# Mixture-of-depths FFN phase: handling of the scratch column for the activation-table warm-up

A Trainium2 kernel in raw Bass, reviewed for correctness before it was run.

## The reference

~~~python
import numpy as np
import jax
import jax.numpy as jnp
def _softmax(x, axis=-1):
    return jax.nn.softmax(x, axis=axis)
def _gelu(x):
    return jax.nn.gelu(x, approximate=True)
def _silu(x):
    return jax.nn.silu(x)
def _sigmoid(x):
    return jax.nn.sigmoid(x)
def _layernorm(x, axis=-1, eps=1e-05):
    m = jnp.mean(x, axis=axis, keepdims=True)
    v = jnp.var(x, axis=axis, keepdims=True)
    return (x - m) / jnp.sqrt(v + eps)
def _scatter_add(tgt, idx, src, axis=0):
    return tgt.at[idx].add(src)
def _segment_sum(src, seg, n):
    return jax.ops.segment_sum(src, seg, n)
kernel_name = 'mk_gnn_ffn_d2_gnn_r16_5592f5'
def setup_inputs(seed: int=0):
    np.random.seed(seed)
    _w = jnp.asarray
    def _rec_inputs():
        import jax
        import jax.numpy as jnp
        _gk = jax.random.key(seed)
        x = -0.0003713 + 1 * jax.random.normal(jax.random.fold_in(_gk, 1), (3125, 256), jnp.float32)
        _s = jax.random.randint(jax.random.fold_in(_gk, 2), (50000,), 0, 3125, jnp.int32)
        _d = jax.random.randint(jax.random.fold_in(_gk, 3), (50000,), 0, 3125, jnp.int32)
        _loop = jnp.arange(3125, dtype=jnp.int32)
        src = jnp.concatenate([_s, _d, _loop])
        dst = jnp.concatenate([_d, _s, _loop])
        _o = jnp.argsort(dst, stable=True)
        src = src[_o]
        dst = dst[_o]
        return (x, src, dst)
    x, src, dst = _rec_inputs()
    def _L0_gnn_setup():
        import jax, jax.numpy as jnp
        import numpy as np
        N = 3125
        E = 50000
        DIN = 256
        DOUT = 64
        H = 4
        NEG_SLOPE = 0.01
        key = jax.random.key(seed)
        k0, k1, k2, k3, k4 = jax.random.split(key, 5)
        h = jax.random.normal(k0, (N, DIN), dtype=jnp.float32)
        src = jax.random.randint(k1, (E,), 0, N)
        dst = jax.random.randint(k2, (E,), 0, N)
        W = jax.random.normal(k3, (H, DOUT, DIN), dtype=jnp.float32) * np.float32(np.sqrt(2.0) * np.sqrt(2.0 / (DIN + DOUT)))
        att = jax.random.normal(k4, (H, 2 * DOUT), dtype=jnp.float32) * np.float32(np.sqrt(2.0) * np.sqrt(2.0 / (2 * DOUT + 1)))
        return {'h': h, 'src': src, 'dst': dst, 'W': W, 'att': att}
    _L0_gnn_all = _L0_gnn_setup()
    _L0_gnn_in = {k: v for k, v in _L0_gnn_all.items() if k in ('W', 'att')}
    del _L0_gnn_all
    def _L0_ffn_setup():
        import jax, jax.numpy as jnp
        import numpy as np
        B, A = (256, 8)
        IN, OUT = (256, 256)
        SH1, SH2 = (256, 128)
        EH1, EH2 = (128, 64)
        E, TOPK = (4, 2)
        def _shared_mlp(x, W1, b1, W2, b2, W3, b3):
            h = jax.nn.relu(x @ W1 + b1)
            h = jax.nn.relu(h @ W2 + b2)
            return h @ W3 + b3
        def _experts_mlp(x, eW1, eb1, eW2, eb2, eW3, eb3):
            h = jax.nn.relu(jnp.einsum('baf,efh->ebah', x, eW1) + eb1[:, None, None, :])
            h = jax.nn.relu(jnp.einsum('ebah,ehg->ebag', h, eW2) + eb2[:, None, None, :])
            o = jnp.einsum('ebag,ego->ebao', h, eW3) + eb3[:, None, None, :]
            return jnp.moveaxis(o, 0, -1)
        key = jax.random.key(seed)
        ks = jax.random.split(key, 16)
        s = 0.05
        return {'x': jax.random.normal(ks[0], (B, A, IN), jnp.float32), 'sW1': jax.random.normal(ks[1], (IN, SH1), jnp.float32) * s, 'sb1': jnp.zeros((SH1,), jnp.float32), 'sW2': jax.random.normal(ks[2], (SH1, SH2), jnp.float32) * s, 'sb2': jnp.zeros((SH2,), jnp.float32), 'sW3': jax.random.normal(ks[3], (SH2, OUT), jnp.float32) * s, 'sb3': jnp.zeros((OUT,), jnp.float32), 'eW1': jax.random.normal(ks[4], (E, IN, EH1), jnp.float32) * s, 'eb1': jnp.zeros((E, EH1), jnp.float32), 'eW2': jax.random.normal(ks[5], (E, EH1, EH2), jnp.float32) * s, 'eb2': jnp.zeros((E, EH2), jnp.float32), 'eW3': jax.random.normal(ks[6], (E, EH2, OUT), jnp.float32) * s, 'eb3': jnp.zeros((E, OUT), jnp.float32), 'gW': jax.random.normal(ks[7], (IN, E), jnp.float32) * s, 'gb': jnp.zeros((E,), jnp.float32)}
    _L0_ffn_all = _L0_ffn_setup()
    _L0_ffn_in = {k: v for k, v in _L0_ffn_all.items() if k in ('sW1', 'sb1', 'sW2', 'sb2', 'sW3', 'sb3', 'eW1', 'eb1', 'eW2', 'eb2', 'eW3', 'eb3', 'gW', 'gb')}
    del _L0_ffn_all
    def _L1_gnn_setup():
        import jax, jax.numpy as jnp
        import numpy as np
        N_NODES = 6250
        F_DIM = 256
        NNZ = 100000
        def _prelu(x, a):
            return jnp.where(x >= 0, x, a * x)
        def _hconv(x, W, b, src, dst, n):
            xt = x @ W
            ones = jnp.ones(src.shape, xt.dtype)
            D = jax.ops.segment_sum(ones, src, num_segments=n)
            B = jax.ops.segment_sum(ones, dst, num_segments=n)
            Dinv = jnp.where(D > 0, 1.0 / D, 0.0)
            Binv = jnp.where(B > 0, 1.0 / B, 0.0)
            m = jax.ops.segment_sum(xt[src], dst, num_segments=n) * Binv[:, None]
            out = jax.ops.segment_sum(m[dst], src, num_segments=n) * Dinv[:, None]
            return out + b
        key = jax.random.key(seed)
        k0, k1, k2, k3 = jax.random.split(key, 4)
        x = jax.random.normal(k0, (N_NODES, F_DIM), dtype=jnp.float32)
        edge_index = jax.random.randint(k1, (2, NNZ), 0, N_NODES, dtype=jnp.int32)
        scale = (2.0 / F_DIM) ** 0.5
        W1 = jax.random.normal(k2, (F_DIM, F_DIM), dtype=jnp.float32) * scale
        W2 = jax.random.normal(k3, (F_DIM, F_DIM), dtype=jnp.float32) * scale
        b1 = jnp.zeros((F_DIM,), jnp.float32)
        b2 = jnp.zeros((F_DIM,), jnp.float32)
        a = jnp.full((1,), 0.25, jnp.float32)
        return {'x': x, 'edge_index': edge_index, 'W1': W1, 'b1': b1, 'W2': W2, 'b2': b2, 'a': a}
    _L1_gnn_all = _L1_gnn_setup()
    _L1_gnn_in = {k: v for k, v in _L1_gnn_all.items() if k in ('W1', 'b1', 'W2', 'b2', 'a')}
    del _L1_gnn_all
    def _L1_ffn_setup():
        import jax, jax.numpy as jnp
        import numpy as np
        B, S, D = (8, 256, 256)
        H = 4 * D
        CAPACITY = 0.5
        key = jax.random.key(seed)
        ks = jax.random.split(key, 6)
        x = jax.random.normal(ks[0], (B, S, D), dtype=jnp.float32)
        attention_mask = jnp.zeros((B, 1, 1, S), dtype=jnp.float32)
        wr = jax.random.normal(ks[1], (D, 1), dtype=jnp.float32) * 0.02
        br = jnp.zeros((1,), dtype=jnp.float32)
        w1 = jax.random.normal(ks[2], (D, H), dtype=jnp.float32) * 0.02
        b1 = jnp.zeros((H,), dtype=jnp.float32)
        w2 = jax.random.normal(ks[3], (H, D), dtype=jnp.float32) * 0.02
        b2 = jnp.zeros((D,), dtype=jnp.float32)
        return {'x': x, 'attention_mask': attention_mask, 'wr': wr, 'br': br, 'w1': w1, 'b1': b1, 'w2': w2, 'b2': b2}
    _L1_ffn_all = _L1_ffn_setup()
    _L1_ffn_in = {k: v for k, v in _L1_ffn_all.items() if k in ('attention_mask', 'wr', 'br', 'w1', 'b1', 'w2', 'b2')}
    del _L1_ffn_all
    return {'x': x, 'src': src, 'dst': dst, 'L0_gnn_W': _L0_gnn_in['W'], 'L0_gnn_att': _L0_gnn_in['att'], 'L0_ffn_sW1': _L0_ffn_in['sW1'], 'L0_ffn_sb1': _L0_ffn_in['sb1'], 'L0_ffn_sW2': _L0_ffn_in['sW2'], 'L0_ffn_sb2': _L0_ffn_in['sb2'], 'L0_ffn_sW3': _L0_ffn_in['sW3'], 'L0_ffn_sb3': _L0_ffn_in['sb3'], 'L0_ffn_eW1': _L0_ffn_in['eW1'], 'L0_ffn_eb1': _L0_ffn_in['eb1'], 'L0_ffn_eW2': _L0_ffn_in['eW2'], 'L0_ffn_eb2': _L0_ffn_in['eb2'], 'L0_ffn_eW3': _L0_ffn_in['eW3'], 'L0_ffn_eb3': _L0_ffn_in['eb3'], 'L0_ffn_gW': _L0_ffn_in['gW'], 'L0_ffn_gb': _L0_ffn_in['gb'], 'L1_gnn_W1': _L1_gnn_in['W1'], 'L1_gnn_b1': _L1_gnn_in['b1'], 'L1_gnn_W2': _L1_gnn_in['W2'], 'L1_gnn_b2': _L1_gnn_in['b2'], 'L1_gnn_a': _L1_gnn_in['a'], 'L1_ffn_attention_mask': _L1_ffn_in['attention_mask'], 'L1_ffn_wr': _L1_ffn_in['wr'], 'L1_ffn_br': _L1_ffn_in['br'], 'L1_ffn_w1': _L1_ffn_in['w1'], 'L1_ffn_b1': _L1_ffn_in['b1'], 'L1_ffn_w2': _L1_ffn_in['w2'], 'L1_ffn_b2': _L1_ffn_in['b2']}
def reference(x, src, dst, L0_gnn_W, L0_gnn_att, L0_ffn_sW1, L0_ffn_sb1, L0_ffn_sW2, L0_ffn_sb2, L0_ffn_sW3, L0_ffn_sb3, L0_ffn_eW1, L0_ffn_eb1, L0_ffn_eW2, L0_ffn_eb2, L0_ffn_eW3, L0_ffn_eb3, L0_ffn_gW, L0_ffn_gb, L1_gnn_W1, L1_gnn_b1, L1_gnn_W2, L1_gnn_b2, L1_gnn_a, L1_ffn_attention_mask, L1_ffn_wr, L1_ffn_br, L1_ffn_w1, L1_ffn_b1, L1_ffn_w2, L1_ffn_b2):
    import jax
    import jax.numpy as jnp
    def _L0_gnn_ref(h, src, dst, W, att):
        import jax, jax.numpy as jnp
        import numpy as np
        N = 3125
        E = 50000
        DIN = 256
        DOUT = 64
        H = 4
        NEG_SLOPE = 0.01
        z = jnp.einsum('ni,hoi->hno', h, W)
        a_src, a_dst = (att[:, :DOUT], att[:, DOUT:])
        e_src = jnp.einsum('hno,ho->hn', z, a_src)
        e_dst = jnp.einsum('hno,ho->hn', z, a_dst)
        e = e_src[:, src] + e_dst[:, dst]
        e = jnp.where(e > 0, e, NEG_SLOPE * e)
        def per_head(e_h, z_h):
            m = jax.ops.segment_max(e_h, dst, num_segments=N)
            m = jnp.where(jnp.isfinite(m), m, 0.0)
            ex = jnp.exp(e_h - m[dst])
            den = jax.ops.segment_sum(ex, dst, num_segments=N)
            alpha = ex / jnp.maximum(den[dst], jnp.float32(1e-16))
            return jax.ops.segment_sum(alpha[:, None] * z_h[src], dst, num_segments=N)
        out = jax.vmap(per_head)(e, z)
        return jnp.transpose(out, (1, 0, 2)).reshape(N, H * DOUT)
    def _L0_ffn_ref(x, sW1, sb1, sW2, sb2, sW3, sb3, eW1, eb1, eW2, eb2, eW3, eb3, gW, gb):
        import jax, jax.numpy as jnp
        import numpy as np
        B, A = (256, 8)
        IN, OUT = (256, 256)
        SH1, SH2 = (256, 128)
        EH1, EH2 = (128, 64)
        E, TOPK = (4, 2)
        def _shared_mlp(x, W1, b1, W2, b2, W3, b3):
            h = jax.nn.relu(x @ W1 + b1)
            h = jax.nn.relu(h @ W2 + b2)
            return h @ W3 + b3
        def _experts_mlp(x, eW1, eb1, eW2, eb2, eW3, eb3):
            h = jax.nn.relu(jnp.einsum('baf,efh->ebah', x, eW1) + eb1[:, None, None, :])
            h = jax.nn.relu(jnp.einsum('ebah,ehg->ebag', h, eW2) + eb2[:, None, None, :])
            o = jnp.einsum('ebag,ego->ebao', h, eW3) + eb3[:, None, None, :]
            return jnp.moveaxis(o, 0, -1)
        all_out = _experts_mlp(x, eW1, eb1, eW2, eb2, eW3, eb3)
        shared = _shared_mlp(x, sW1, sb1, sW2, sb2, sW3, sb3)
        gates = jax.nn.softmax(x @ gW + gb, axis=-1)
        topv, topi = jax.lax.top_k(gates, TOPK)
        topw = jax.nn.softmax(topv, axis=-1)
        sel = jnp.take_along_axis(all_out, topi[:, :, None, :], axis=-1)
        gated = jnp.sum(sel * topw[:, :, None, :], axis=-1)
        return shared + gated
    def _L1_gnn_ref(x, edge_index, W1, b1, W2, b2, a):
        import jax, jax.numpy as jnp
        import numpy as np
        N_NODES = 6250
        F_DIM = 256
        NNZ = 100000
        def _prelu(x, a):
            return jnp.where(x >= 0, x, a * x)
        def _hconv(x, W, b, src, dst, n):
            xt = x @ W
            ones = jnp.ones(src.shape, xt.dtype)
            D = jax.ops.segment_sum(ones, src, num_segments=n)
            B = jax.ops.segment_sum(ones, dst, num_segments=n)
            Dinv = jnp.where(D > 0, 1.0 / D, 0.0)
            Binv = jnp.where(B > 0, 1.0 / B, 0.0)
            m = jax.ops.segment_sum(xt[src], dst, num_segments=n) * Binv[:, None]
            out = jax.ops.segment_sum(m[dst], src, num_segments=n) * Dinv[:, None]
            return out + b
        src, dst = (edge_index[0], edge_index[1])
        n = x.shape[0]
        h = _prelu(_hconv(x, W1, b1, src, dst, n), a)
        h = _hconv(h, W2, b2, src, dst, n) + x
        return _prelu(h, a)
    def _L1_ffn_ref(x, attention_mask, wr, br, w1, b1, w2, b2):
        import jax, jax.numpy as jnp
        import numpy as np
        B, S, D = (8, 256, 256)
        H = 4 * D
        CAPACITY = 0.5
        b, s, d = x.shape
        weights = (jnp.einsum('bsd,do->bso', x, wr) + br)[..., 0]
        k = max(1, int(CAPACITY * s))
        kk = k - 1 if k > 1 else 1
        _, idx = jax.lax.top_k(weights, k)
        sel_idx = idx[:, :kk]
        sel = jnp.take_along_axis(x, sel_idx[:, :, None], axis=1)
        h = jax.nn.gelu(jnp.einsum('bkd,dh->bkh', sel, w1) + b1)
        y = jnp.einsum('bkh,hd->bkd', h, w2) + b2
        w_sel = jnp.take_along_axis(weights, sel_idx, axis=1)
        y = y * w_sel[..., None]
        batch_idx = jnp.arange(b)[:, None]
        processed = jnp.zeros_like(x).at[batch_idx, sel_idx].set(y)
        return processed + x
    edge_index = jnp.stack([src, dst])
    x = x + _L0_gnn_ref(_layernorm(x, axis=-1), src, dst, L0_gnn_W, L0_gnn_att)
    x = x + _L0_ffn_ref(_layernorm(x, axis=-1)[None], L0_ffn_sW1, L0_ffn_sb1, L0_ffn_sW2, L0_ffn_sb2, L0_ffn_sW3, L0_ffn_sb3, L0_ffn_eW1, L0_ffn_eb1, L0_ffn_eW2, L0_ffn_eb2, L0_ffn_eW3, L0_ffn_eb3, L0_ffn_gW, L0_ffn_gb)[0]
    x = x + _L1_gnn_ref(_layernorm(x, axis=-1), edge_index, L1_gnn_W1, L1_gnn_b1, L1_gnn_W2, L1_gnn_b2, L1_gnn_a)
    x = x + _L1_ffn_ref(_layernorm(x, axis=-1)[None], L1_ffn_attention_mask, L1_ffn_wr, L1_ffn_br, L1_ffn_w1, L1_ffn_b1, L1_ffn_w2, L1_ffn_b2)[0]
    return x
_drawn_inputs = setup_inputs
def setup_inputs(seed=0):
    import zlib
    import numpy as np
    out = dict(_drawn_inputs(seed))
    spreads = {'L0_ffn_sb1': (0.0, 0.522),
     'L0_ffn_sb2': (0.0, 0.1),
     'L0_ffn_sb3': (0.0, 0.1),
     'L0_ffn_eb1': (0.0, 0.8),
     'L0_ffn_eb2': (0.0, 0.606),
     'L0_ffn_eb3': (0.0, 0.1),
     'L0_ffn_gb': (0.0, 0.518),
     'L1_gnn_b1': (0.0, 0.1),
     'L1_gnn_b2': (0.0, 0.1),
     'L1_ffn_b1': (0.0, 0.8),
     'L1_ffn_b2': (0.0, 0.8)}
    factors = {'L1_ffn_wr': 7.147, 'L1_ffn_w1': 8.0, 'L1_ffn_w2': 8.0}
    for name, (base, spread) in spreads.items():
        noise = np.random.default_rng([zlib.crc32(name.encode()), seed]).standard_normal(out[name].shape)
        drawn = base * np.exp(spread * noise) if base else spread * noise
        out[name] = jnp.asarray(drawn.astype(out[name].dtype))
    for name, factor in factors.items():
        out[name] = (out[name] * factor).astype(out[name].dtype)
    return out
~~~

## The kernel before

This version failed with a data race:

~~~text
RaceCondition: Single-core race (core 0)
WRITE(f_warm) without proper synchronization with prior op WRITE(f_warm) which is DVE instruction #1661, but this WRITE is only synchronized with DVE instructions through #1660.
Prior Instruction I-32105 : DVE Memset out=[dt.float32@f_warm_set:[[1, 125], [1, 1]]] mode=Const constant=0 
Current Instruction I-32410 : ACT Activation out=[dt.float32@f_warm_set:[[1, 125], [1, 1]]] in=[dt.float32@x_eps_set:[[1, 125], [1, 1]], 0, 1, 0] func=ActivationFunctionType.Gelu_apprx_tanh 
~~~

Parts that the change does not touch are left out, as marked.

~~~python
import concourse.bass as bass
from concourse import mybir
from contextlib import ExitStack, contextmanager
import itertools
FP32 = mybir.dt.float32
BF16 = mybir.dt.bfloat16
FP32R = mybir.dt.float32r
I32 = mybir.dt.int32
ALU = mybir.AluOpType
ACT = mybir.ActivationFunctionType
AXX = mybir.AxisListType.X
N = 3125
P = 125
T = N // P
U = 5
F = 256
KF = F // 128
HEADS = 4
DH = F // HEADS
E = 103125
ROW = E // P
G = U
NG = N // G
SEG = 32
WIN = 256
NSEG = WIN // SEG
SROWS = 3224
KROW = 832
KROWS = 124
KSEG = KROW // SEG
KWIDE = KROW + WIN - SEG
PAD_DST = 5120
EPS = 1e-5
BIG = 1e30
BANKS = [(0, 1), (2, 3), (4,)]
QB = U * P
HI_MASK = -4096
# ... lines 38 to 40 left out
WP = W3 + 1
ARENA = T * HEADS * 2 * WP
HIDDEN = 1024
WIDE = 30.0
MASK_SCALE = 2.0 ** 80
SPLIT = ((0, 112), (112, P))
TOPK = N // 2 - 1
BITS = 4
NQ = 2 ** BITS
NR = 32 // BITS
XR = F + 4
RB = 3
CSPLIT = ((0, 112), (112, P))
# ... lines 54 to 56 left out
def scope(nc, k=None):
    with ExitStack() as ctx:
        own = ExitStack()
        sems = []
        def sb(name, shape, dt):
            return ctx.enter_context(nc.sbuf_tensor(name, shape, dt))
        def pb(name, shape, dt):
            return ctx.enter_context(nc.psum_tensor(name, shape, dt))
        def sem(name):
            sems.append(own.enter_context(nc.semaphore(name)))
# ... lines 67 to 135 left out
def edges_and_projection_phase(k):
    nc = k.nc
    v, a, t_, g = nc.vector, nc.scalar, nc.tensor, nc.gpsimd
    NB = 2 * U
    LAST = E - (KROWS - 1) * KROW
    KSPLIT = ((0, 112), (112, KROWS))
    with scope(nc, k) as (sb, pb, sem):
        X = k.X
        zs = k.arena[:, :].bitcast(FP32).rearrange("p (t s) -> p t s", t=T)[:, :, 0:HEADS * D1]
        HT = sb("hT_batch", [128, 2, KF, QB], FP32)
# ... lines 146 to 201 left out
        HEAD = KSEG + 1
        NDC, WAC = NB * HEAD, KF * 2 * HEADS
# ... lines 204 to 533 left out
HB = [(0, 1, 2), (3, 4)]
PAIR = [0, 1, 2, 0, 1]
BACK = [2, 2, 5, 3, 3]
TQ = 4
TR_AFTER = [(0, 1), (2,), (3, 4), (5,), (6,)]
NTB = (T + TQ - 1) // TQ
# ... lines 540 to 923 left out
def gat_attend_phase(k, name, planes):
    nc = k.nc
    v, a, t_ = nc.vector, nc.scalar, nc.tensor
    TT = T * len(planes)
    RC, R1, R2 = 2, 3, 2
    NC = (N + 511) // 512
    NR = (T + 6) // 7
# ... lines 931 to 1107 left out
GROUPS = ((0, 4), (4, 4), (8, 4), (12, 4), (16, 4), (20, 5))
RING = 3
SLOTS = 13
EARLY = 2
# ... lines 1112 to 1128 left out
LAST_DATA = U - 2
# ... lines 1130 to 1140 left out
def gat_separable_phase(k):
    nc = k.nc
    v, a, t_ = nc.vector, nc.scalar, nc.tensor
    NM = len(GROUPS)
    BANK = ((0, 1, 2, 3, 4), (5, 6, 7, 3, 4))
    ORDER = (3, 4, 0, 1, 2)
    SHARED, OWN = (3, 4), (0, 1, 2)
    WHOLE = 2
    WHOLE_HEADS = (0, 1)
    W0, WN = GROUPS[WHOLE]
    SETS = U * HEADS
# ... lines 1152 to 1341 left out
HALF = (QB + 1) // 2
HALVES = [(0, HALF), (HALF, QB - HALF)]
def column(ap):
    return ap.rearrange("(p a) -> p a", a=1)
def moe_phase(k):
# ... lines 1347 to 1351 left out
    PAIRS = EX // 2
    KNOWN = (slice(0, LAST_DATA * U), slice((LAST_DATA + 1) * U, T))
    FO = 2 * (1 + NB1 + PAIRS + 1)
    E1 = EX + 1
    GR = 4 * E1
    with scope(nc, k) as (sb, pb, sem):
        H = sb("h_moe", [P, U, F], FP32)
        HT = sb("hT_moe", [128, KF, QB], FP32)
        st = sb("bn_st_m", [P, U, 6], FP32)
        mv = sb("bn_mv_m", [P, U, 2], FP32)
        MV = k.MV
        std = sb("std_m", [P, T], FP32)
        rstd = sb("rstd_m", [P, T], FP32)
        eps = sb("eps_m", [P, 1], FP32)
        warm = sb("warm_m", [P, 1], FP32)
        w1 = sb("moe_w1", [128, KF, NB1, 128], FP32)
        w2p = sb("moe_w2p", [128, EX, 128], FP32)
# ... lines 1369 to 1419 left out
        with nc.Block() as block:
# ... lines 1421 to 1616 left out
            def _(act):
# ... lines 1618 to 1678 left out
                layers(U - 1, True)
                a.activation(warm[:, :], eps[:, :], ACT.Sqrt)
                for u in range(U):
                    hi_row(U - 2, u)
# ... lines 1683 to 1810 left out
SURE = TOPK - QB - (TOPK - QB) % P
SURE_T = T - U
NTS = SURE // P
NT = NTS + (TOPK - SURE + P - 1) // P
BIGP = 2000000.0
LOWEST = -3.4e38
SCAN = 16
# ... lines 1818 to 1946 left out
def convolutions_phase(k, name, counts, countsT, later):
    nc = k.nc
    v, a, t_ = nc.vector, nc.scalar, nc.tensor
    X = k.X
    NS = U * len(counts)
    TB = NS * U
    NB = 4 * U
    RF = 5
    STEPS = [counts, countsT, counts, countsT]
    LAST = ((0, 1, 2), (3, 4)) if len(counts) == 1 else (tuple(range(U)),)
    COLS = ((0, 3 * P + 1), (3 * P, QB))
    TAKE = ((0, 3 * P), (3 * P, QB))
    Q_LAST = 4 * U - 1
    COUNTS_AT = ((0, 20), (0, 24), (1, 5), (1, 10), (1, 15), (1, 20)) if len(counts) == 1 else ()
    with scope(nc, later) as (sb, pb, sem):
        pa, ring, rstd, c_in = k.pa, k.ring, k.rstd, k.c_in
        pb_ = sb(name + "parts_b", [P, T, X2], FP32R)
        ROWS = [pa, pb_, pa, pb_]
# ... lines 1965 to 1982 left out
        W = sb(name + "w", [128, 2, KF, F], FP32)
# ... lines 1984 to 2298 left out
                    if n == 1:
                        dve.wait_ge(wide_done, TB * U + RB * U)
                        row_degrees()
                    with dve.Fori(0, U) as i:
                        dve.wait_ge(hi_done, U * n + U + i)
                        if n % 2 == 0:
                            sums_out(n, i)
                            products_out(n, i)
                        else:
                            means_out(n, i)
                            rows_out(n, i)
                dve.wait_ge(hi_done, 4 * U)
                choice_start(v, s1)
                for i in range(U - 1):
                    residual(i)
                    if i == U - 2:
                        weights(i - 1)
                        rest(i - 1)
                    means_out(3, i)
                    rows_out(3, i)
                    v.nop().then_inc(x_done, 1)
                    if 0 < i < U - 2:
                        weights(i - 1)
                        rest(i - 1)
                weights(U - 2)
                v.tensor_copy(s1.wcol[:, :], k.stat[:, 0:SURE_T, 2])
                v.drain()
                for r in range(NR):
                    choice_round(dve, v, k, s1, r)
                dve.wait_ge(wide_done, TB * (Q_LAST + len(LAST)) + RB * U)
                choice_places(dve, v, k, s1, k.early_pos, k.early_ids)
                dve.wait_ge(resid_done, 1)
                for some in LAST:
                    means_out(3, U - 1, some)
            @block.scalar
            def _(act):
                def last_root():
                    act.wait_ge(eps_set, 1)
                    a.activation(std[:, (U - 1) * U:T], k.MV[:, (U - 1) * U:T, 1], ACT.Sqrt, bias=eps[:, 0:1])
                    a.drain().then_inc(std_done, 1)
                act.sem_inc(wide_done, RB * U)
                act.sem_inc(wide_used, RF)
                def hi(n, i):
                    act.wait_ge(top_done, U * (n + 1) + i + 1)
                    a.activation(ROWS[(n + 1) % 2][:, bass.ds(i * U, U), F:2 * F], tmp[:, :, :], ACT.Copy).then_inc(hi_done, 1)
                def widen(n, i, before):
                    q = U * n + i
                    for s in range(NS):
                        for w in range(U):
                            t = s * U + w
                            if t in before:
                                before[t]()
                            if w == 0:
                                act.wait_ge(c_in[s % U], 32 * (len(counts) * q + s // U + 1))
                            act.wait_ge(wide_used, TB * q + t + 1)
                            tile = ring[:, bass.ds((i * NS + (NS * U * n + s)) % RB, 1), w, :].rearrange("p a d -> p (a d)")
                            if n == 0:
                                a.activation(wide[:, t % RF, :], tile, ACT.Copy,
                                             accum_out=row_sums[:, bass.ds(i, 1), s, w:w + 1].rearrange("p a c -> p (a c)")).then_inc(wide_done, 1)
                            else:
                                a.activation(wide[:, t % RF, :], tile, ACT.Copy).then_inc(wide_done, 1)
                def roots(i):
                    act.wait_ge(x_done, i + 1)
                    a.activation(std[:, i * U:(i + 1) * U], k.MV[:, i * U:(i + 1) * U, 1], ACT.Sqrt, bias=eps[:, 0:1])
                    a.drain().then_inc(root_done, 1)
                for n in range(3):
                    if n == 0:
                        widen(0, 0, {U - 1: last_root, 2 * U + 2: lambda: hi(-1, U - 1)})
                    else:
                        widen(n, 0, {3 * U + 2: lambda: hi(n - 1, U - 1)})
                    with act.Fori(1, U) as i:
                        widen(n, i, {3 * U + 2: lambda: hi(n, i - 1)})
                widen(3, 0, {3 * U + 2: lambda: hi(2, U - 1)})
                for i in range(1, U - 1):
                    widen(3, i, {3 * U + 2: lambda: roots(i - 1)})
                for part, some in enumerate(LAST):
                    c0, c1 = some[0] * P, (some[-1] + 1) * P
                    for t in range(TB):
                        s = t // U
                        if part == 0 and t == 3 * U + 4:
                            roots(U - 2)
                        if t % U == 0:
                            act.wait_ge(c_in[s % U], 32 * (len(counts) * (Q_LAST + part) + s // U + 1))
                        act.wait_ge(wide_used, TB * (Q_LAST + part) + t + 1)
                        a.activation(wide[:, t % RF, c0:c1], ring[:, (NS * (Q_LAST + part) + s) % RB, t % U, c0:c1], ACT.Copy).then_inc(wide_done, 1)
def ffn_phase(k):
    nc = k.nc
    v, a, t_ = nc.vector, nc.scalar, nc.tensor
    X, wr = k.X, k.args
    HB8 = HIDDEN // 128
    TAIL = TOPK - (NT - 1) * P
    GROUP = ((0, 3), (3, NTS - 3), (NTS, 3), (NTS + 3, NT - NTS - 3))
    NGR = len(GROUP)
    EARLY_GROUPS = 2
    ROWS = [P] * (NT - 1) + [TAIL]
    L = U - 1
    last = slice(L * U, T)
    def cols(g):
        t0, n = GROUP[g]
        return sum(ROWS[t0:t0 + n])
    def banks(g):
        t0, n = GROUP[g]
        return [list(range(s, min(s + 2, n))) for s in range(0, n, 2)]
    BANKN = [len(banks(g)) for g in range(NGR)]
    with scope(nc) as (sb, pb, sem):
        H = sb("f_h", [P, NT, F], FP32)
        late = sb("f_rows_in", [P, NT - NTS, XR], FP32)
        HT = sb("f_hT", [128, 2, KF, QB], FP32)
        w1, b1 = k.ffn_w1, k.ffn_b1
        w2 = sb("f_w2", [128, HB8, F], FP32)
        b2 = sb("f_b2", [P, F], FP32)
        A = sb("f_a", [128, HB8, QB], FP32)
        std = sb("f_std", [P, T], FP32)
        st = sb("f_bn_st", [P, U, 6], FP32)
        mv = sb("f_bn_mv", [P, U, 2], FP32)
        warm = sb("f_warm", [P, 1], FP32)
        rest = sb("f_rest", [P, 2 * U, F], FP32)
        junk, tmp = rest[:, 0:U, :], rest[:, U:2 * U, :]
        full = k.last_rows
        keep = sb("f_keep", [P, SURE_T], FP32)
        lowest = sb("f_lowest", [P, SURE_T], FP32)
        pos = sb("f_pos", [P, T], FP32)
        ids = sb("f_ids", [P, NT - NTS], I32)
        s = Choice(sb, sem, "f_", T, TOPK - SURE, NT - NTS)
        ps_t = pb("f_ps_t", [128, 2, 512], FP32)
        ps_f = pb("f_ps_f", [128, 2, 512], FP32)
        ps_o = pb("f_ps_o", [128, 2, 2, 512], FP32)
        spare = ps_o[0:P, 0, 1, F:512]
        s.put_sums(spare[:, 0:NR * NQ], spare[:, NR * NQ:NR * NQ + 4 * T], spare[:, NR * NQ + 4 * T:NR * NQ + 4 * T + 2 * (NT - NTS)])
        std_done, x_done, wt_done = sem("f_std_done"), sem("f_x_done"), sem("f_wt_done")
        x_stored, w_in, b_in = sem("f_x_stored"), sem("f_w_in"), sem("f_b_in")
        rows_in = [*k.early_in, sem("f_rows_in2"), sem("f_rows_in3")]
        rest_done, rest_stored = sem("f_rest_done"), sem("f_rest_stored")
        h_ready, t_ready, ht_ready = sem("f_h_ready"), sem("f_t_ready"), sem("f_ht_ready")
        f_done, f_out, o_done, o_free = sem("f_done"), sem("f_out"), sem("f_o_done"), sem("f_o_free")
        y_done, y_stored = sem("f_y_done"), sem("f_y_stored")
        def rows(c):
            return k.early_rows[0:ROWS[c], c, :] if c < NTS else late[0:ROWS[c], c - NTS, :]
        def row_ids(c):
            return k.early_ids[0:ROWS[c], c:c + 1] if c < NTS else ids[0:ROWS[c], c - NTS:c - NTS + 1]
        with nc.Block() as block:
            @block.sync
            def _(sp):
                sp.dma_start(b2[:, :], wr["L1_ffn_b2"].unsqueeze(0).to_broadcast([P, F])).then_inc(b_in, 16)
                sp.dma_start(w2[:, :, :], wr["L1_ffn_w2"].rearrange("(q i) o -> i q o", i=128)).then_inc(w_in, 16)
                sp.wait_ge(x_done, 1)
                for lo_, hi_ in SPLIT:
                    sp.dma_start(rows_of_block(k.x_dram, L)[lo_:hi_, :, 0:F], X[lo_:hi_, last, :]).then_inc(x_stored, 16)
                sp.wait_ge(wt_done, 1)
                sp.dma_start(rows_of_block(k.x_dram, L)[:, :, F:XR], k.stat[:, last, :]).then_inc(x_stored, 16)
                sp.wait_ge(rest_done, 1)
                for lo_, hi_ in SPLIT:
                    sp.dma_start(k.out.rearrange("(t p) f -> p t f", p=P)[lo_:hi_, (L - 1) * U:T, :], rest[lo_:hi_, :, :]).then_inc(rest_stored, 16)
                sp.wait_ge(x_stored, 48)
                sp.wait_ge(rest_stored, 32)
                sp.wait_ge(y_stored, 16 * NT)
            @block.gpsimd
            def _(pool):
                g_ = nc.gpsimd
                clear_past(k, pool)
                pool.wait_ge(s.ids_done, 1)
                pool.wait_ge(x_stored, 48)
                for g in range(EARLY_GROUPS, NGR):
                    t0, n = GROUP[g]
                    for c in range(t0, t0 + n):
                        g_.indirect_dma_start(out=rows(c), out_offset=None, in_=k.x_dram,
                                              in_offset=bass.IndirectOffsetOnAxis(ap=row_ids(c), axis=0)).then_inc(rows_in[g], 16)
                pool.wait_ge(rest_stored, 32)
                for c in range(NT):
                    pool.wait_ge(y_done, c + 1)
                    g_.indirect_dma_start(out=k.out, out_offset=bass.IndirectOffsetOnAxis(ap=row_ids(c), axis=0),
                                          in_=rows(c)[:, 0:F], in_offset=None).then_inc(y_stored, 16)
            @block.vector
            def _(dve):
                def normalize(g):
                    t0, n = GROUP[g]
                    dve.wait_ge(rows_in[g], 16 * n)
                    for c in range(t0, t0 + n):
                        x = rows(c)
                        v.tensor_scalar(H[0:ROWS[c], c, :], x[:, 0:F], x[:, F:F + 1], x[:, F + 1:F + 2], ALU.subtract, ALU.mult).then_inc(h_ready, 1)
                    v.drain()
                    for c in range(t0, t0 + n):
                        x = rows(c)
                        v.tensor_tensor(out=x[:, 0:F], in0=x[:, 0:F], in1=H[0:ROWS[c], c, :], op=ALU.add)
                    v.drain()
                def results(g):
                    t0, n = GROUP[g]
                    for b, tiles in enumerate(banks(g)):
                        dve.wait_ge(o_done, sum(BANKN[0:g]) + b + 1)
                        for i, u in enumerate(tiles):
                            c = t0 + u
                            m = ROWS[c]
                            v.tensor_tensor(out=H[0:m, c, :], in0=ps_o[0:m, g % 2, b, i * F:(i + 1) * F], in1=b2[0:m, :], op=ALU.add)
                        v.drain().then_inc(o_free, 1)
                        for u in tiles:
                            c = t0 + u
                            x = rows(c)
                            v.scalar_tensor_tensor(out=x[:, 0:F], in0=H[0:ROWS[c], c, :], scalar=x[:, F + 2:F + 3], in1=x[:, 0:F],
                                                   op0=ALU.mult, op1=ALU.add)
                        v.drain().then_inc(y_done, len(tiles))
                v.memset(warm[:, :], 0.0)
                choice_start(v, s)
                v.tensor_scalar(keep[:, :], k.early_pos[:, :], SURE - 0.5, None, ALU.is_gt)
                v.tensor_scalar(lowest[:, :], k.early_pos[:, :], SURE - 0.5, LOWEST, ALU.is_lt, ALU.mult)
                v.tensor_scalar(tmp[:, :, :], full, 0.0, k.slope[:, 0:1], ALU.min, ALU.mult)
                v.drain()
                v.tensor_tensor(out=keep[:, :], in0=k.stat[:, 0:SURE_T, 2], in1=keep[:, :], op=ALU.mult)
                v.scalar_tensor_tensor(out=full, in0=full, scalar=0.0, in1=tmp[:, :, :], op0=ALU.max, op1=ALU.add)
                v.drain()
                v.tensor_tensor(out=s.wcol[:, 0:SURE_T], in0=keep[:, :], in1=lowest[:, :], op=ALU.add)
                normalize(0)
                v.tensor_tensor(out=X[:, last, :], in0=X[:, last, :], in1=full, op=ALU.add)
                v.drain()
                for u in range(U):
                    v.bn_stats(out=st[:, u, :], in_=X[:, L * U + u, :])
                v.drain()
                for u in range(U):
                    v.bn_aggr(out=mv[:, u, :], in_=st[:, u, :])
                v.drain()
                v.tensor_copy(k.MV[:, last, :], mv[:, :, :])
                v.drain().then_inc(x_done, 1)
                normalize(1)
                row_weights(dve, std_done, 1, v, k, std, L, junk)
                v.tensor_copy(s.wcol[:, last], k.stat[:, last, 2])
                v.drain().then_inc(wt_done, 1)
                for r in range(NR):
                    choice_round(dve, v, k, s, r)
                choice_places(dve, v, k, s, pos, ids)
                dve.wait_ge(b_in, 16)
                results(0)
                rest_rows(v, k, L - 1, rest[:, 0:U, :])
                normalize(2)
                rest_rows(v, k, L, rest[:, U:2 * U, :])
                v.nop().then_inc(rest_done, 1)
                normalize(3)
                for g in range(1, NGR):
                    results(g)
            @block.scalar
            def _(act):
                a.activation(warm[:, :], k.eps[:, :], ACT.Gelu_apprx_tanh)
                def copies(g):
                    t0, n = GROUP[g]
                    for b, tiles in enumerate(banks(g)):
                        act.wait_ge(t_ready, sum(BANKN[0:g]) + b + 1)
                        for i, u in enumerate(tiles):
                            m = ROWS[t0 + u]
                            done = a.activation(HT[:, g % 2, :, u * P:u * P + m],
                                                ps_t[:, b, i * KF * P:(i + 1) * KF * P].rearrange("p (q c) -> p q c", c=P)[:, :, 0:m], ACT.Copy)
                        done.then_inc(ht_ready, 1)
                def hidden(g):
                    n = cols(g)
                    for o in range(HB8):
                        m = HB8 * g + o
                        act.wait_ge(f_done, m + 1)
                        a.activation(A[:, o, 0:n], ps_f[:, m % 2, 0:n], ACT.Gelu_apprx_tanh, bias=b1[:, o:o + 1]).then_inc(f_out, 1)
                copies(0)
                for g in range(NGR):
                    hidden(g)
                    if g == 0:
                        act.wait_ge(x_done, 1)
                        a.activation(std[:, last], k.MV[:, last, 1], ACT.Sqrt, bias=k.eps[:, 0:1])
                        a.drain().then_inc(std_done, 1)
                    if g + 1 < NGR:
                        copies(g + 1)
                        act.wait_ge(o_done, sum(BANKN[0:g + 1]))
            @block.tensor
            def _(pe):
                def transposes(g):
                    t0, n = GROUP[g]
                    for b, tiles in enumerate(banks(g)):
                        if g:
                            pe.wait_ge(ht_ready, sum(BANKN[0:g]))
                        for i, u in enumerate(tiles):
                            c = t0 + u
                            m = ROWS[c]
                            pe.wait_ge(h_ready, c + 1)
                            for q in range(KF):
                                done = t_.transpose(ps_t[:, b, (i * KF + q) * P:(i * KF + q) * P + m],
                                                    H[0:m, c, q * 128:(q + 1) * 128], k.ident[0:m, 0:m])
                        done.then_inc(t_ready, 1)
                def hidden(g, after={}):
                    pe.wait_ge(ht_ready, sum(BANKN[0:g + 1]))
                    n = cols(g)
                    for o in range(HB8):
                        m = HB8 * g + o
                        if m > 1:
                            pe.wait_ge(f_out, m - 1)
                        for q in range(KF):
                            done = t_.matmul(ps_f[:, m % 2, 0:n], w1[:, q, o * 128:(o + 1) * 128], HT[:, g % 2, q, 0:n],
                                             start=(q == 0), stop=(q == KF - 1))
                        done.then_inc(f_done, 1)
                        if o in after:
                            after[o]()
                def results(g, after={}):
                    t0, n = GROUP[g]
                    pe.wait_ge(f_out, HB8 * (g + 1))
                    for b, tiles in enumerate(banks(g)):
                        if g > 1:
                            pe.wait_ge(o_free, sum(BANKN[0:g - 2]) + min(b + 1, BANKN[g - 2]))
                        for i, u in enumerate(tiles):
                            m = ROWS[t0 + u]
                            for o in range(HB8):
                                done = t_.matmul(ps_o[0:m, g % 2, b, i * F:(i + 1) * F], A[:, o, u * P:u * P + m], w2[:, o, :],
                                                 start=(o == 0), stop=(o == HB8 - 1))
                            if u == tiles[-1]:
                                done.then_inc(o_done, 1)
                            if u in after:
                                after[u]()
                def count(r):
                    return lambda: choice_counts(pe, t_, k, s, r)
                transposes(0)
                hidden(0)
                transposes(1)
                pe.wait_ge(w_in, 16)
                results(0, {0: count(0), 1: count(1), 2: count(2)})
                hidden(1, {0: count(3), 2: count(4), 3: count(5), 5: count(6), 6: count(7), 7: lambda: choice_masks(pe, t_, k, s)})
                results(1, {1: lambda: choice_ids(pe, t_, s)})
                for g in range(EARLY_GROUPS, NGR):
                    transposes(g)
                    hidden(g)
                    results(g)
def enter_branch(nc):
    for engine in (nc.sync, nc.gpsimd, nc.vector, nc.scalar, nc.tensor):
        engine.nop()
def program(nc, **args):
    k = Env()
    k.nc = nc
    k.past, k.past_sems = ExitStack(), []
    (k.x, k.src, k.dst, k.L0_gnn_W, k.L0_gnn_att) = (args[n] for n in ("x", "src", "dst", "L0_gnn_W", "L0_gnn_att"))
    k.args = args
    k.out = args["out"]
    def dram(name, shape, dt):
        return nc.dram_tensor(name, shape, dt, kind="Internal").ap()
    k.z_dram = dram("z_dram", [T, P, HEADS, D1], FP32)
    k.es_dram = dram("es_dram", [T, HEADS, P], FP32)
    k.ed_dram = dram("ed_dram", [HEADS, T, P], FP32)
    k.key_win = dram("key_win", [SROWS, WIN], FP32)
    k.rows_dram = dram("rows_dram", [2, HEADS, T, P], FP32)
    k.x_dram = dram("x_dram", [N, XR], FP32)
    k.counts = dram("counts", [N, N], BF16)
    k.countsT = dram("countsT", [N, N], BF16)
    k.counts_low = dram("counts_low", [N, N], BF16)
    k.countsT_low = dram("countsT_low", [N, N], BF16)
    with scope(nc) as (sb, pb, sem):
        k.win_in, k.more_in = sem("win_in"), sem("more_in")
        k.blk_stored, k.ed_first = sem("blk_stored"), sem("ed_first")
        k.tr_stored, k.mask_done, k.kinds_done = sem("tr_stored"), sem("mask_done"), sem("kinds_done")
        k.ident = sb("ident", [128, 128], FP32)
        k.ident_bf = sb("ident_bf", [128, 128], BF16)
        k.ones = sb("ones", [128, 128], FP32)
        k.iota_row = sb("iota_row", [128, P], BF16)
        k.es = sb("es", [P, T, HEADS], FP32)
        k.ed = sb("ed", [P, T, HEADS], FP32)
        k.mx = sb("mx", [P, T, HEADS], FP32)
        k.base = sb("base_seg", [P, U], FP32)
        k.rounds = sb("rounds", [1, 1], I32)
        k.cut_mem = sb("cut_mem", [128, 2 * U * F], BF16)
        k.cutG = k.cut_mem[:, 0:4 * NG].rearrange("q (a g e c) -> q a g e c", g=U, e=2, c=2)
        k.rowG, k.colG = k.cutG[:, :, :, 0, :], k.cutG[:, :, :, 1, :]
        k.MV = sb("row_stats", [P, T, 2], FP32)
        k.dst_sums = sb("dst_sums", [P, T, 2], FP32)
        k.top = sb("es_top", [P, HEADS], FP32)
        k.es_mask = sb("es_mask", [P, T, HEADS], FP32)
        k.dst_exp = sb("dst_exp", [P, T, HEADS, 2], FP32)
        k.num_mem = sb("head_sums", [P, HEADS * U * D1], FP32)
        k.num = k.num_mem[:, :].rearrange("p (h u c) -> p h u c", h=HEADS, u=U)
        k.den = sb("head_shares", [P, HEADS, U, 1], FP32)
        k.x_mem = sb("X", [128, T, F], FP32)
        k.X = k.x_mem[0:P]
        with nc.sbuf_tensor("iota_mem", [128, GROUPS[2][1] * HEADS * WP], BF16) as k.iota_mem, nc.sbuf_tensor("arena", [P, ARENA], BF16) as k.arena:
            k.iota_rep = k.iota_mem[:, 0:2 * U * P * 2].rearrange("p (g r c) -> p g r c", g=2 * U, c=2)
            setup_phase(k)
            edges_and_projection_phase(k)
            rounds = nc.values_load(k.rounds[0:1, 0:1], min_val=1, max_val=(SROWS * SEG) // WIN)
            with nc.sbuf_tensor("ed_rows", [P, HEADS, QB], FP32) as k.ed_b, nc.sbuf_tensor("blk", [P, T * QB + 1], BF16) as blk_mem, \
                    nc.sbuf_tensor("kinds_mem", [128, T * QB + 2 * N + 1], BF16) as k.kinds_all:
                k.kinds_mem = k.kinds_all[0:P]
                k.blk = blk_mem[:, 0:T * QB].rearrange("p (t d) -> p t d", t=T)
                count_phase(k)
                with nc.If_cmp(rounds.val, 2, "IS_GE"):
                    enter_branch(nc)
                    clear_past_phase(k)
                    clear_low_phase(k)
                    with nc.Fori(1, rounds) as r:
                        more_windows_phase(k, r)
                        more_counts_phase(k)
                    transpose_counts_phase(k, "th_", k.counts, k.countsT, True, 0)
                    transpose_counts_phase(k, "tl_", k.counts_low, k.countsT_low, False, 1)
                    k.acc = blk_mem[:, :].bitcast(FP32)[:, 0:HEADS * T * D1].rearrange("p (h t c) -> p h t c", h=HEADS, t=T)
                    gat_attend_phase(k, "two_", [k.counts, k.counts_low])
                    gat_finish_phase(k)
                with nc.Else():
                    enter_branch(nc)
                    gat_separable_phase(k)
                nc.end_all_ifs()
        k.pa = sb("parts_a", [P, T, X2], FP32R)
        k.ring_mem = sb("ring", [P, RB * U * QB + 1], BF16)
        k.ring = k.ring_mem[:, 0:RB * U * QB].rearrange("p (a t d) -> p a t d", a=RB, t=U)
        k.rstd = sb("conv_rstd", [P, T], FP32)
        k.c_in = [sem(f"c_in{s}") for s in range(U)]
        moe_phase(k)
# ... lines 2700 to 2732 left out
_INS = ['x', 'src', 'dst', 'L0_gnn_W', 'L0_gnn_att', 'L0_ffn_sW1', 'L0_ffn_sb1', 'L0_ffn_sW2', 'L0_ffn_sb2', 'L0_ffn_sW3',
# ... lines 2734 to 2736 left out
def kernel(**inputs):
# ... lines 2738 to 2743 left out
    for name in _INS:
        a = _np.ascontiguousarray(inputs[name])
        arrays[f"in_{name}_dram"] = a
        args[name] = nc.dram_tensor(f"in_{name}_dram", a.shape, _mybir.dt.from_np(a.dtype), kind="ExternalInput").ap()
    args["out"] = nc.dram_tensor("out_0_dram", (3125, 256), _mybir.dt.float32, kind="ExternalOutput").ap()
# ... lines 2749 to 2752 left out
~~~

## The change

The last feed-forward phase opens its ScalarE stream with a dummy Gelu, so that the activation table is loaded while the first rows are still being normalized and transposed. The dummy takes its input from the epsilon column that the program already holds and writes a one-column scratch tensor that nothing reads. The change makes ScalarE the only engine that touches that scratch column, so the warm-up needs no semaphore and the VectorE stream starts directly with the choice set-up.

~~~diff
--- before.py
+++ after.py
@@ -2495,9 +2495,8 @@
                             x = rows(c)
                             v.scalar_tensor_tensor(out=x[:, 0:F], in0=H[0:ROWS[c], c, :], scalar=x[:, F + 2:F + 3], in1=x[:, 0:F],
                                                    op0=ALU.mult, op1=ALU.add)
                         v.drain().then_inc(y_done, len(tiles))
-                v.memset(warm[:, :], 0.0)
                 choice_start(v, s)
                 v.tensor_scalar(keep[:, :], k.early_pos[:, :], SURE - 0.5, None, ALU.is_gt)
                 v.tensor_scalar(lowest[:, :], k.early_pos[:, :], SURE - 0.5, LOWEST, ALU.is_lt, ALU.mult)
                 v.tensor_scalar(tmp[:, :, :], full, 0.0, k.slope[:, 0:1], ALU.min, ALU.mult)
~~~

## The check

The check is the build for the chip, then a run in the instruction-level simulator with its race detector on. The run must end, and the outputs must be finite and agree with the reference within bounds. The ways it can end:

A. it passes
B. a data race: two accesses to the same memory (SBUF, PSUM or DRAM) that nothing orders, a PSUM bank conflict among them
C. a semaphore race: a wait that different increments can meet, or an increment or clear that is not ordered with a wait and can change what the wait sees
D. deadlock or hang: instructions wait on each other for ever, whether the build finds the cycle, the simulator stops, or the run times out
E. NaN or inf turns up in an output or on the way
F. wrong values: finite, but they differ from the reference by more than the check allows
G. a read of memory that was never written or still holds another tile's data, or an access out of bounds
H. the build refuses the kernel: no space, an operand or instruction that the hardware rules do not allow, or a check of the builder such as low-precision accumulation
I. the chip stops the program with an error

## The review, before the run

**The scratch column `warm`.** The reported conflict was between `v.memset(warm[:, :], 0.0)` on VectorE and `a.activation(warm[:, :], k.eps[:, :], ACT.Gelu_apprx_tanh)` on ScalarE. Both stood first in their streams, and no semaphore joined them. With the memset gone, the visible phase has one access to `warm`, the activation's write. It covers all 125 partitions of the single column. The activation reads `k.eps`, not `warm`, so the memset supplied no needed value, and no read of unwritten bytes appears.

**Older users of the same bytes.** The earlier message says that the activation was synchronized with VectorE through #1660, and the memset was #1661. On entry to the block ScalarE was therefore already ordered behind everything VectorE had done before it. The old memset wrote the same bytes without a complaint, so no DMA from an earlier phase was pending on them from VectorE's side. The allocation does not move.

**The source `k.eps`.** No visible line of this phase writes it. It is the bias of the later `ACT.Sqrt`, so it must already hold EPS. Its set-up lies in an omitted part, but a VectorE write before #1661 is already ordered at the block entry. Gelu of 1e-5 is finite.

**Lost ordering.** The memset had no `then_inc`, so no semaphore count changes. `choice_start(v, s)` now comes first on VectorE, behind the same block entry. Nothing visible depended on the memset as a spacer between two VectorE instructions.

**Sizes.** TOPK is 1561, SURE is 875, NTS is 7, NT is 13 and TAIL is 61. The groups hold 3, 4, 3 and 3 tiles, two banks each, with 375, 500, 375 and 311 columns. All fit QB of 625 and a 512-column bank.

**Progress.**
- `normalize(0)` gives `h_ready` 3, `transposes(0)` gives `t_ready` 2, and `copies(0)` gives `ht_ready` 2. `hidden(0)` on both engines brings `f_out` to 8.
- ScalarE then waits for `x_done`, which VectorE raises before `normalize(1)` and `row_weights`, so `std_done` arrives and there is no cycle.
- PE's `results(0)` raises `o_done` to 2 with counts 0 to 2 interleaved. ScalarE's wait before `hidden(1)` asks for exactly 2.
- `x_stored` reaches 32 plus 16, matching both waits for 48. `rest_stored` reaches 32. `y_done` rises by tiles to 13.

**Reuse of buffers.** `A` is rewritten only after `o_done` for the previous group. `HT[:, g % 2]` is rewritten two groups later, after ScalarE has consumed every `f_done` of the group that read it. `ps_f` alternates under `f_out >= m - 1`. `ps_t` is guarded by `ht_ready`, and `ps_o` from group 2 on by `o_free`. `H` is overwritten in `results` only after `o_done`, which follows the transposes that read it. The scatter to `k.out` waits for `rest_stored`, then for `y_done` of each tile.

**Least trusted place.** `spare = ps_o[0:P, 0, 1, F:512]` shares a bank with tile 2 of group 0. The counts need 128 + 100 + 12 = 240 of its 256 columns, so bytes are disjoint. However, PE can go from `count(1)` straight into tile 2's matmuls while VectorE reads that count from the same bank. The Trainium skill's PSUM page says that such overlap in one bank and quadrant collides even at disjoint columns. The inner waits of `choice_counts` are not shown, so this stays open. The change does not touch it, but the previous run stopped before reaching it. Accumulation is safe: tile 2's eight matmuls run consecutively, and `count(2)` starts only after the last of them.

**Numerics.** `warm` feeds nothing, so the change alters no output value. The earlier run did not reach the output comparison, which leaves a small risk of wrong values.

A 0.89, B 0.05, C 0.01, D 0.01, E 0.005, F 0.02, G 0.005, H 0.005, I 0.005

Forecast: A

## The result

The version failed with a data race.

~~~text
PsumBankConflict: PSUM bank conflict (core 0): DVE READ(f_ps_o) and the earlier PE WRITE(f_ps_o) both use PSUM bank 5, partitions 0-31, and nothing orders them: the earlier instruction is PE instruction #11125 and engine DVE is only synchronized with PE instructions through #11117. Two engines may not access one 2048-byte PSUM bank within the same 32-partition quadrant at the same time, reads included and whether or not their bytes overlap (here partitions 0-124 on PE and 0-124 on DVE): the bank is one single-ported RAM per partition and the hardware does not arbitrate. On trn2 the NEFF runs to completion and NRT reports TRAINIUM_NC_ERROR_TYPE_PSUM_COLLISION (NRT_EXEC_COMPLETED_WITH_ERR, code 1004), a colliding read can return corrupted data and a colliding Activation or DVE write is mostly dropped; measured for every pairing of a PE write, an Activation read or write and a DVE read or write in one block, clean across quadrants and across banks. Order the two with a semaphore wait, or put them on different banks. (neuron-cc's scheduler fences such pairs, in a pass concourse does not run; Tile serializes the accesses to each PSUM bank.)
Prior Instruction I-32578 :  PE Matmult out=[dt.float32@f_ps_o_set+512:[[2048, 125], [1, 256]]] in=[dt.float32@f_w2_set+1792:[[2048, 128], [1, 256]], dt.float32@f_a_set+4625:[[5000, 128], [1, 125]]] start_tensor_calc=False stop_tensor_calc=True tile_size=(128, 128) tile_position=(0, 0)  update:S[f_o_done]++1
Current Instruction I-32192 : DVE TensorScalarPtr wait:S[f_sum_psum]>=2 out=[dt.float32@f_ind_set:[[15, 125], [1, 15]], dt.float32@f_found_set+1:[[8, 125], [1, 1]]] in=[dt.float32@f_ps_o_set+784:[[2048, 125], [1, 15]], 686, 0] op0=AluOpType.is_ge reverse0=False op1=AluOpType.add reverse1=False apply_transpose=False is_tensor_scalar_addr=False is_scalar_tensor_tensor=False is_tensor_tensor_scan=False negate_second_output=False 
~~~

## The repair

A later version passed the same check. Against the failing version:

~~~diff
--- before.py
+++ after.py
@@ -2417,19 +2417,19 @@
         full = k.last_rows
         keep = sb("f_keep", [P, SURE_T], FP32)
         lowest = sb("f_lowest", [P, SURE_T], FP32)
         pos = sb("f_pos", [P, T], FP32)
         ids = sb("f_ids", [P, NT - NTS], I32)
         s = Choice(sb, sem, "f_", T, TOPK - SURE, NT - NTS)
         ps_t = pb("f_ps_t", [128, 2, 512], FP32)
         ps_f = pb("f_ps_f", [128, 2, 512], FP32)
         ps_o = pb("f_ps_o", [128, 2, 2, 512], FP32)
-        spare = ps_o[0:P, 0, 1, F:512]
+        spare = ps_t[0:P, 1, :]
         s.put_sums(spare[:, 0:NR * NQ], spare[:, NR * NQ:NR * NQ + 4 * T], spare[:, NR * NQ + 4 * T:NR * NQ + 4 * T + 2 * (NT - NTS)])
         std_done, x_done, wt_done = sem("f_std_done"), sem("f_x_done"), sem("f_wt_done")
         x_stored, w_in, b_in = sem("f_x_stored"), sem("f_w_in"), sem("f_b_in")
         rows_in = [*k.early_in, sem("f_rows_in2"), sem("f_rows_in3")]
         rest_done, rest_stored = sem("f_rest_done"), sem("f_rest_stored")
         h_ready, t_ready, ht_ready = sem("f_h_ready"), sem("f_t_ready"), sem("f_ht_ready")
         f_done, f_out, o_done, o_free = sem("f_done"), sem("f_out"), sem("f_o_done"), sem("f_o_free")
         y_done, y_stored = sem("f_y_done"), sem("f_y_stored")
         def rows(c):
@@ -2603,18 +2603,19 @@
                                 done.then_inc(o_done, 1)
                             if u in after:
                                 after[u]()
                 def count(r):
                     return lambda: choice_counts(pe, t_, k, s, r)
                 transposes(0)
                 hidden(0)
                 transposes(1)
                 pe.wait_ge(w_in, 16)
+                pe.wait_ge(ht_ready, sum(BANKN[0:EARLY_GROUPS]))
                 results(0, {0: count(0), 1: count(1), 2: count(2)})
                 hidden(1, {0: count(3), 2: count(4), 3: count(5), 5: count(6), 6: count(7), 7: lambda: choice_masks(pe, t_, k, s)})
                 results(1, {1: lambda: choice_ids(pe, t_, s)})
                 for g in range(EARLY_GROUPS, NGR):
                     transposes(g)
                     hidden(g)
                     results(g)
 def enter_branch(nc):
     for engine in (nc.sync, nc.gpsimd, nc.vector, nc.scalar, nc.tensor):
~~~

## Which parts matter

Each of these was run through the same check:

- only the part of the repair at lines 2426 to 2426 (from `spare = ps_o[0:P, 0, 1, F:512]`) of the failing version: failed with a data race ("PsumBankConflict: PSUM bank conflict (core 0): PE WRITE(f_ps_t) and the earlier Activation READ(f_ps_t) both use PSUM bank 1, partitions 0-31, and nothing orders them: the earlier instruction is Activation instruction #1850 and engine PE is only synchronized with Activation instructions through #1846. Two engines may not access one 2048-byte PSUM bank within the same 32-partition quadrant at the same time, reads included and whether or not their bytes overlap (here partitions 0-127 on Activation and 0-124 on PE): the bank is one single-ported RAM per par")
- only the part of the repair at lines 2612 to 2612 (from `results(0, {0: count(0), 1: count(1), 2: count(2)})`) of the failing version: failed with a data race, as before

## Why

**The fault.** Two uses of one PSUM bank meet here. `ps_o` is `[128, 2, 2, 512]` in FP32, so each last dimension fills one bank. In `results(0)`, tile `u = 2` is the only tile of bank index `b = 1` and writes columns 0 to 255 of `ps_o[.., 0, 1, ..]`. The line `spare = ps_o[0:P, 0, 1, F:512]` puts the choice sums in columns 256 to 511 of that bank. The bytes are disjoint; the bank and its quadrants are shared.

PE's order follows from `results(0, {0: count(0), 1: count(1), 2: count(2)})`: tile 0, `count(0)`, tile 1, `count(1)`, tile 2, `count(2)`. Tiles 0 and 1 lie in the other bank. VectorE reads the second count while PE is free to start tile 2. The only wait at the head of the bank loop is under `if g > 1:`, so group 0 has none.

The message fits this pair:

- The PE output offset 512 is column 0 of that bank. `f_w2_set+1792` is 7 × 256, so `o = 7`. `f_a_set+4625` is 7 × 625 + 250, so `u = 2`. It is tile 2's last matmul, and it raises `f_o_done`.
- The VectorE input offset 784 is 768 + 16, the second group of `NQ` = 16 sums in `spare`. Its wait is `S[f_sum_psum]>=2`.
- PE #11125 against #11117 is a gap of eight, the number of matmuls of tile 2. VectorE's wait therefore reaches the instruction just before them, if each matmul takes one number.

The removed memset is unrelated to this conflict. The conflicting lines were already there; the earlier run stopped at `f_warm`, which this run no longer reports.

**The repair.** `spare = ps_t[0:P, 1, :]` moves the sums to the second bank of the transposes, so tile 2 and the sums no longer share a bank. That removes the reported pair.

The new bank has another user. `copies(1)` on ScalarE reads it for the second bank of group 1's tiles. PE's wait for `f_out` in `results(0)` covers only the Gelus of group 0, and `copies(1)` comes after those in ScalarE's order. The added `pe.wait_ge(ht_ready, sum(BANKN[0:EARLY_GROUPS]))` waits for 4, which means both copies are finished before `count(0)` writes the bank.

The runs of parts decide that both lines are needed. The new bank alone failed on PE `WRITE(f_ps_t)` against Activation `READ(f_ps_t)` in bank 1. The wait alone failed as before. Together they passed.

This is a cure: one line separates the two uses, and the other orders the use it newly creates. Later transposes into the second `ps_t` bank wait for `h_ready` from `normalize(2)`, which VectorE issues after `choice_places`.

**Not settled.** The bodies of `choice_counts` and `choice_round` are not shown, so their own waits are known only through the message.

## On a chip

It can do harm on a chip: by the Trainium skill's PSUM page, a TensorE write and a VectorE read that overlap in time in one bank and quadrant raise `PSUM_COLLISION`, end with status 1004, and can give the reader wrong data even at disjoint columns. Here the reader compares the choice counts, so a corrupted read could change which rows are chosen; no run shown was made on a chip.

## The review in hindsight

The review found the place and the mechanism, then chose another letter. It wrote that "PE can go from `count(1)` straight into tile 2's matmuls while VectorE reads that count from the same bank", and cited the rule on disjoint columns. The step that went wrong is the weighing: "The inner waits of `choice_counts` are not shown, so this stays open. The change does not touch it". B then received 0.05.

Two visible things argued for a much higher chance. In `results`, the wait before a bank's matmuls stands under `if g > 1:`, so nothing in the shown code holds tile 2 of group 0 until VectorE has read the sums of `count(1)`. The review's line that `ps_o` is guarded "from group 2 on by `o_free`" is true, and it leaves group 0 without a shown guard. Protection could come from a wait after the matmul of `count(1)`, at the end of `choice_counts`. Such a wait would stall PE for VectorE's read, whereas the `after` tables interleave counts with tiles.

That the change does not touch the place was no reassurance, because the earlier run had stopped at an earlier conflict, as the review itself said. The left-out helper bodies do leave some real uncertainty, and that is not the review's fault.

## What to carry to other kernels

When a PSUM bank is shared by parking small results in its unused columns, check ordering by bank and 32-partition quadrant, not by byte. For each read or write of the parked data, find the waits that keep other engines' accesses to that bank from overlapping it in time. When the parked data moves to another bank, repeat the check for that bank's users: here the move alone failed against ScalarE's copies. A run that stopped at one race says nothing about the code that it did not reach.
